# A change to a kernel

A Trainium2 kernel in raw Bass. Each change is traced through the code before it is run; then its result is given, and at the end why.

## The inputs

From the reference program:

~~~python
kernel_name = 'mk_prb_d2_jaxref_r4_862a79'
~~~

The reference program's inputs, by name, type and shape:

~~~text
L0_attn_x: float32 [2, 2048, 256]
L0_attn_Wqa: float32 [256, 64]
L0_attn_Wqb: float32 [64, 256]
L0_attn_Wkva: float32 [256, 32]
L0_attn_Wkvb: float32 [32, 128]
L0_attn_Wout: float32 [256, 256]
L0_attn_bout: float32 [256]
L0_ffn_Wg: float32 [256, 8]
L0_ffn_W_in: float32 [8, 256, 1024]
L0_ffn_W_out: float32 [8, 512, 256]
L1_attn_key_param: float32 [1, 32, 256]
L1_attn_Wq: float32 [256, 256]
L1_attn_bq: float32 [256]
L1_attn_Wk: float32 [256, 256]
L1_attn_bk: float32 [256]
L1_attn_Wv: float32 [256, 256]
L1_attn_bv: float32 [256]
L1_attn_Wo: float32 [256, 256]
L1_attn_bo: float32 [256]
L1_ffn_gate_w: float32 [8, 256]
L1_ffn_lb_bias: float32 [8]
L1_ffn_expert_gate_w: float32 [8, 128, 256]
L1_ffn_expert_up_w: float32 [8, 128, 256]
L1_ffn_expert_down_w: float32 [8, 256, 128]
L1_ffn_shared_gate_w: float32 [256, 256]
L1_ffn_shared_up_w: float32 [256, 256]
L1_ffn_shared_down_w: float32 [256, 256]
~~~

## The kernel

This version passes the check below. Parts that the changes do not touch are left out, as marked.

~~~python
from contextlib import ExitStack
import concourse.bass as bass
from concourse import mybir
F32 = mybir.dt.float32
F32R = mybir.dt.float32r
BF16 = mybir.dt.bfloat16
U32 = mybir.dt.uint32
ALU = mybir.AluOpType
ACT = mybir.ActivationFunctionType
AX = mybir.AxisListType
P = 128
B, S, E = 2, 2048, 256
NT = B * S
TILES = NT // P
EC = E // P
CH = 512
NCH = NT // CH
TPC = CH // P
H, KVH, D = 16, 4, 16
QL, KVL = 64, 32
NX, TOPK, F = 8, 2, 512
# ... lines 22 to 26 left out
LAT = QL + KVL
COMB = LAT + NX
NEG = -1.0e30
PARTS = 3
VW = 32
RUNS = ((0, 3), (3, 2), (5, 1))
STACK = 6 * D
HP = 2
HPAIRS = B * H // HP
TERMS = ((0, 0), (0, 1), (1, 0))
NQ = S // CH
QT = S // P
HEADS = B * H
def stack(d, q, k, n):
    head, cols = n % (H // HP) * HP, bass.ds(n // (H // HP) * S, S)
    for r, (g, m) in enumerate(RUNS):
        rows = slice(g * D, (g + m) * D)
        for h in range(HP):
            yield q[rows, h], d["q_parts"][0:m, bass.ds(head * D + h * D, D), cols].rearrange("a p n -> a p n")
        yield k[rows, :], d["k_parts"][r:r + 1, bass.ds(head // (H // KVH) * D, D), cols].to_broadcast([m, D, S])
def head_values(d, n):
    return d["v"][bass.ds(n // (H // HP) * NQ, NQ), bass.ds(n % (H // HP) // 2, 1)].rearrange("c o p n -> p (c o) n")
class Steps:
    def __init__(self, eng, sem):
        self.eng, self.sem, self.n = eng, sem, 0
    def did(self, ins):
        ins.then_inc(self.sem, 1)
        self.n += 1
    def all_done(self):
        self.eng.wait_ge(self.sem, self.n)
def latents(nc, d, s):
    with ExitStack() as ctx:
        def sb(name, shape, dt=F32):
            return ctx.enter_context(nc.sbuf_tensor(name, shape, dt))
        def pb(name, shape, dt=F32):
            return ctx.enter_context(nc.psum_tensor(name, shape, dt))
        def sem(name):
            return ctx.enter_context(nc.semaphore("lat_" + name))
        ident = s["ident"]
        logits = s["logits"]
        wcomb = sb("wcomb", [P, EC, COMB])
        wqb = sb("wqb", [QL, H * D])
        wqb_swap = sb("wqb_swap", [QL, H * D])
        wkvb = sb("wkvb", [LAT, KVH * D, 2])
        wk = sb("wk", [LAT, KVH * D])
        wk_swap = sb("wk_swap", [LAT, KVH * D])
# ... lines 73 to 79 stand in the diff
        var_eps = sb("var_eps", [P, TPC])
        std = sb("std", [P, TPC])
        rstd = sb("rstd", [P, TPC])
        xn = [sb(f"xn{u}", [P, TPC, E]) for u in range(2)]
        xnT = [sb(f"xnT{u}", [P, EC, CH]) for u in range(2)]
        comb = [sb(f"comb{u}", [COMB, CH]) for u in range(2)]
        by_cos = [sb(f"by_cos{k}", [P, CH]) for k in range(3)]
# ... lines 87 to 100 stand in the diff
        x_in = [sem(f"x_in{u}") for u in range(2)]
        stats_ready = sem("stats_ready")
        var_ready = sem("var_ready")
        std_ready = sem("std_ready")
        rstd_ready = sem("rstd_ready")
        xn_ready = sem("xn_ready")
        xn_out = [sem(f"xn_out{u}") for u in range(2)]
        xnT_made = sem("xnT_made")
        xnT_ready = sem("xnT_ready")
        comb_made = sem("comb_made")
        comb_ready = sem("comb_ready")
        vl_made = sem("vl_made")
        vl_ready = sem("vl_ready")
        v_filled = sem("v_filled")
        ident_in = sem("ident_in")
        v_out = [sem(f"v_out{u}") for u in range(2)]
        pair_made = sem("pair_made")
        pair_used = sem("pair_used")
        rot_ready = sem("rot_ready")
        high_ready = sem("high_ready")
# ... lines 121 to 236 stand in the diff
                (wcomb[:, :, LAT:COMB], d["Wg"].rearrange("(k p) n -> p k n", p=P)),
                (wqb[:], d["Wqb"]),
                (wkvb[QL:LAT], d["Wkvb"].rearrange("k (n two) -> k n two", two=2)),
            ):
                act.dma_start(dst, src).then_inc(weights_in, 16)
            std_of(0)
            act.wait_ge(weights_in, 16 * 5)
            q_pair = wqb[:].rearrange("k (n two) -> k n two", two=2)
            q_swap = wqb_swap[:].rearrange("k (n two) -> k n two", two=2)
            k_pair = wkvb[QL:LAT, :, 0].rearrange("k (n two) -> k n two", two=2)
            k_swap = wk_swap[QL:LAT].rearrange("k (n two) -> k n two", two=2)
            for dst, src in (
                (q_swap[:, :, 0], q_pair[:, :, 1]), (q_swap[:, :, 1], q_pair[:, :, 0]),
                (k_swap[:, :, 0], k_pair[:, :, 1]), (k_swap[:, :, 1], k_pair[:, :, 0]),
                (wk[QL:LAT], wkvb[QL:LAT, :, 0]), (wv[QL:LAT], wkvb[QL:LAT, :, 1]),
# ... lines 252 to 377 stand in the diff
            return ctx.enter_context(nc.sbuf_tensor("at_" + name, shape, dt))
        def pb(name, shape, dt=F32):
            return ctx.enter_context(nc.psum_tensor("at_" + name, shape, dt))
        def sem(name):
            return ctx.enter_context(nc.semaphore("at_" + name))
        attn, ident = s["attn"], s["ident"]
        NA, NB, NE_ = 3, 3, 20
        MR = PARTS
        HALF_T = QT // 2
        QKS = STACK + MR
        q = [s["q0"]] + [sb(f"q{i}", [QKS, HP, S], BF16) for i in range(1, 3)]
        k = [s["k0"]] + [sb(f"k{i}", [QKS, S], BF16) for i in range(1, 3)]
        vs = [sb(f"v{i}", [P, NQ, TPC, VW]) for i in range(3)]
        identb = sb("identb", [P, P], BF16)
        blank = sb("blank", [P, VW])
        hide = sb("hide", [P, CH])
        junk = [sb(f"junk{i}", [P, CH], BF16) for i in range(4)]
        piece_max = sb("piece_max", [P, HP, QT, NQ])
        neg_max = sb("neg_max", [P, HP, QT])
        neg_rest = sb("neg_rest", [P, HP, QT])
        max_parts = sb("max_parts", [P, 2, HP, MR, HALF_T], BF16)
        max_rows = [sb(f"max_rows{i}", [HP * MR * HALF_T, P], BF16) for i in range(2)]
        wt = [sb(f"wt{i}", [P, CH]) for i in range(NE_)]
        raw = [sb(f"raw{i}", [P, CH]) for i in range(2)]
        xrow = [[sb(f"xrow{i}{k}", [P, E]) for k in range(2)] for i in range(2)]
        KT = TOPK * TILES
        regions = [s["down"][:].rearrange("p a b -> p (a b)"), s["to_scores"][:].rearrange("p a b -> p (a b)"),
# ... lines 405 to 413 left out
        logits, gates = s["logits"], s["gates"]
# ... lines 415 to 426 left out
        pA = [pb(f"A{i}", [P, CH]) for i in range(NA)]
        pB = [pb(f"B{i}", [P, CH]) for i in range(NB)]
        pO = [pb(f"O{i}", [P, CH]) for i in range(2)]
# ... lines 430 to 458 left out
        Bp = [(j, kt, max(0, kt - 4 * j) * P) for j in range(NQ) for kt in range(4 * j + 4)]
# ... lines 460 to 462 left out
        END = [sum(1 for b in Bp if b[0] <= j) for j in range(NQ)]
# ... lines 464 to 479 left out
        def wait(eng, sm, v):
            if not isinstance(v, int) or v > 0:
                eng.wait_ge(sm, v)
# ... lines 483 to 486 left out
        def _(sp):
            sp.dma_start(hide[:], d["c_hide"]).then_inc(consts_in, 16)
            def load(n):
                wait(sp, wt_used, PER_B * (n - 2))
                for dst, src in stack(d, q[n % 3], k[n % 3], n):
                    sp.dma_start(dst, src).then_inc(heads_in[n % 3], 16)
                sp.dma_start(vs[n % 3][:].rearrange("p c t n -> p c (t n)"), head_values(d, n)).then_inc(heads_in[n % 3], 16)
            def max_store(n, half, copied):
                sp.wait_ge(a_used, copied)
                for h in range(HP):
                    rows = q[n % 3][STACK:QKS, h, half * S // 2:(half + 1) * S // 2]
                    sp.dma_start(rows.rearrange("a (t n) -> a t n", n=P),
                                 max_rows[half][h * MR * HALF_T:(h + 1) * MR * HALF_T, :]).then_inc(max_in[half], 16)
            sp.dma_start(vs[0][:].rearrange("p c t n -> p c (t n)"), head_values(d, 0)).then_inc(first_values, 16)
            load(1)
# ... lines 502 to 504 left out
            for n in range(HPAIRS):
                last = n == HPAIRS - 1
                max_store(n, 1, PER_A * HPAIRS + 2 if last else PER_A * (n + 1) + M1_SLOT + 2)
                if n + 2 < HPAIRS:
                    load(n + 2)
# ... lines 510 to 512 left out
        def _(pool):
# ... lines 514 to 522 left out
            def fetch(n):
                for w in range(2):
# ... lines 525 to 527 left out
                    pool.dma_start(xrow[n % 2][w][:], d["xn"][t * P:(t + 1) * P]).then_inc(xrow_in[n % 2], 16)
            def dispatch(n):
                pool.wait_ge(xrow_in[n % 2], 32 * (n // 2 + 1))
                for w in range(2):
                    for c in (2 * n + w, TILES + 2 * n + w):
                        pool.indirect_dma_start(
                            out=d["buf"], out_offset=bass.IndirectOffsetOnAxis(ap=s["slot_put"][:, c:c + 1], axis=0),
# ... lines 535 to 570 left out
        def _(act):
            def raw_copy(n, j):
                G = NQ * n + j
                act.wait_ge(wt_used, PER_B * n + HP * END[j])
                wait(act, oT_made, G - 1)
                act.copy(raw[j % 2][:], pO[j % 2][:]).then_inc(o_ready, 1)
            def round_(n, u, first):
                for p in range(NPC):
                    j, kt, q0 = Bp[p]
                    for h in range(HP):
# ... lines 581 to 583 left out
                        act.activation(wt[(HP * p + h) % NE_][:, q0:CH], pB_of(p, h, u)[:, q0:CH], ACT.Exp,
                                       scale=D ** -0.5).then_inc(wt_ready, 1)
                    for jj in range(NQ):
                        late = jj == NQ - 1
# ... lines 588 to 600 left out
            with act.Fori(1, HPAIRS // 2) as j:
                for u in range(2):
                    round_(2 * j + u, u, False)
            raw_copy(HPAIRS - 1, NQ - 1)
        @block.tensor
        def _(pe):
# ... lines 607 to 619 left out
            def piece_b(n, u, p, h):
# ... lines 621 to 627 left out
                pe.matmul(pB_of(p, h, u)[:, q0:CH], k[n % 3][:, kt * P:(kt + 1) * P],
                          q[n % 3][:, h, j * CH + q0:(j + 1) * CH], start=True, stop=True).then_inc(b_made, 1)
            def values(n, p4):
                pe.wait_ge(wt_ready, PER_B * n + HP * (p4 + VG))
                wait(pe, hidden, PER_D * n + DIAG[p4 + VG])
                j = Bp[p4][0]
                if Bp[p4][1] == 0:
                    wait(pe, o_kept, NQ * n + j - 1)
                for p in range(p4, p4 + VG):
                    kt, q0 = Bp[p][1:]
                    for h in range(HP):
                        rows = slice(VW * (2 * h + kt % 2), VW * (2 * h + kt % 2 + 1))
                        late = kt == 1 and q0 > 0
                        if late:
                            pe.matmul(pO[j % 2][rows, 0:q0], blank[:], wt[(HP * p4 + h) % NE_][:, 0:q0],
                                      start=True, stop=False)
                        pe.matmul(pO[j % 2][rows, q0:CH], vs[n % 3][:, kt // TPC, kt % TPC, :],
                                  wt[(HP * p + h) % NE_][:, q0:CH], start=kt < 2 and not late,
                                  stop=kt >= 4 * j + 2).then_inc(wt_used, 1)
            def turn(n, j):
                G = NQ * n + j
                pe.wait_ge(o_ready, G + 1)
                for t in range(TPC):
                    ins = pe.transpose(pX_of(j)[:, t, :], raw[j % 2][:, t * P:(t + 1) * P], ident[:])
                ins.then_inc(oT_made, 1)
# ... lines 653 to 686 left out
            for p in range(NPC):
                for h in range(HP):
                    piece_a(0, p, h)
                if p == M1_AT:
                    pe.wait_ge(a_made, M1_SLOT)
                    pe.sem_inc(a_made, 2)
# ... lines 693 to 703 left out
        def _(dve):
            dve.memset(blank[:], 0.0).then_inc(filled, 1)
            dve.memset(piece_max[:], NEG).then_inc(filled, 1)
            dve.tensor_copy(identb[:], ident[:]).then_inc(filled, 1)
# ... lines 708 to 711 left out
            def choose(p):
                if p < TILES // 2:
                    for t in (2 * p, 2 * p + 1):
                        dve.max(top[:, t], logits[:, t]).then_inc(route_step, 1)
                elif p < TILES:
                    dve.wait_ge(route_step, 2 * (p - TILES // 2) + 2)
                    for t in (2 * p - TILES, 2 * p - TILES + 1):
                        dve.max_index(top_at[:, t], top[:, t], logits[:, t]).then_inc(route_step, 1)
                elif p == 32:
                    dve.tensor_tensor(shifted, logits[:], over_experts(top[:, :, 0]), ALU.subtract).then_inc(route_step, 1)
# ... lines 722 to 736 left out
            def place(p):
# ... lines 738 to 742 left out
                elif COUNT_AT < p <= COUNT_AT + NX:
# ... lines 744 to 746 left out
                    dve.tensor_tensor_scan(by_expert(run_count)[:, :, e], ones, by_expert(tile_count)[:, :, e],
                                           0.0, ALU.mult, ALU.add).then_inc(route_step, 1)
# ... lines 749 to 754 left out
                elif p == 23:
                    dve.wait_ge(route_step, 81)
                    dve.tensor_tensor(run_count, tile_before, chosen, ALU.mult).then_inc(route_step, 1)
# ... lines 758 to 760 left out
                elif p == 25:
                    dve.wait_ge(route_step, 83)
                    dve.tensor_scalar(within, loc, float(CAP), None, ALU.is_lt).then_inc(route_step, 1)
                    dve.tensor_scalar(drop, loc, float(CAP), FAR, ALU.is_ge, ALU.mult).then_inc(route_step, 1)
                    dve.scalar_tensor_tensor(slot, expert.rearrange("p k t -> p (k t)"), float(CAP), loc,
                                             ALU.mult, ALU.add).then_inc(route_step, 1)
# ... lines 767 to 780 left out
                elif p == 31:
                    dve.wait_ge(route_step, 92)
                    for k in range(TOPK):
                        dve.tensor_tensor(prob[:, k], top_shift[:, k], inv, ALU.mult).then_inc(route_step, 1)
                elif p == 32:
                    dve.wait_ge(route_step, 94)
                    dve.tensor_tensor(kept, prob.rearrange("p k t -> p (k t)"), within, ALU.mult).then_inc(route_step, 1)
# ... lines 788 to 796 left out
                elif p == 36:
                    dve.wait_ge(route_step, 98)
                    for k in range(TOPK):
                        dve.tensor_tensor(gates[:, k], kept[:, k * TILES:(k + 1) * TILES], inv_denom,
                                          ALU.mult).then_inc(route_step, 1)
# ... lines 802 to 837 left out
            def keep(n, j):
                dve.wait_ge(oT_made, NQ * n + j + 1)
                dst = attn[:, n // (H // HP) * QT + j * TPC:n // (H // HP) * QT + (j + 1) * TPC,
                           n % (H // HP) * HP:n % (H // HP) * HP + HP, :]
                src = pX_of(j).rearrange("p t (h a n) -> p t h n a", h=HP, n=VW)[:, :, :, 0:D + 1, :]
                dve.tensor_reduce(dst, src, AX.X, ALU.add).then_inc(o_kept, 1)
# ... lines 844 to 868 left out
            for p in range(NPC):
                for h in range(HP):
                    maximum(0, p, h)
                if p == M1_AT:
                    dve.wait_ge(a_used, M1_SLOT)
                    dve.sem_inc(a_used, 2)
# ... lines 875 to 881 left out
def layer1_weights(nc, d, s):
    with ExitStack() as ctx:
        def sb(name, shape, dt=F32):
            return ctx.enter_context(nc.sbuf_tensor("lw_" + name, shape, dt))
        def pb(name, shape, dt=F32):
            return ctx.enter_context(nc.psum_tensor("lw_" + name, shape, dt))
        def sem(name):
            return ctx.enter_context(nc.semaphore("lw_" + name))
        ident = s["ident"]
# ... lines 891 to 898 left out
        wv = sb("wv", [P, EC, E])
# ... lines 900 to 920 left out
        turned = sem("turned")
# ... lines 922 to 939 left out
        def _(sp):
# ... lines 941 to 946 left out
            ):
                sp.dma_start(dst, src, allow_slow_non_contiguous=True).then_inc(small_in, 16)
            for e in range(MLPS):
                i = e % NW
                if e >= NW:
                    sp.wait_ge(turned, 2 * (e - NW + 1))
                if e < NX:
                    gate, up, down = d["expert_gate_w"][e], d["expert_up_w"][e], d["expert_down_w"][e]
                else:
                    part = slice((e - NX) * I1, (e - NX + 1) * I1)
                    gate, up, down = d["shared_gate_w"][part], d["shared_up_w"][part], d["shared_down_w"][:, part]
                sp.dma_start(gate_n[i][:], gate).then_inc(mlp_in[i], 16)
                sp.dma_start(up_n[i][:], up).then_inc(mlp_in[i], 16)
                sp.dma_start(down_n[i][:], halves(down)).then_inc(mlp_in[i], 16)
        @block.tensor
        def _(pe):
            st = Steps(pe, pe_step)
            def mlp(e):
# ... lines 965 to 969 left out
                for k in range(EC):
                    cols = slice(k * P, (k + 1) * P)
                    pe.transpose(pG[b][:, k, :], gate_n[i][:, cols], ident[:])
                    ins = pe.transpose(pG[b][:, EC + k, :], up_n[i][:, cols], ident[:])
                ins.then_inc(turned, 1)
                for k in range(EC):
                    ins = pe.transpose(pD[b][:, k, :], down_n[i][:, k, :], ident[:])
                ins.then_inc(turned, 1)
# ... lines 978 to 1019 left out
        def _(act):
            for e in range(MLPS):
                act.wait_ge(turned, 2 * e + 2)
                act.copy(s["gate_up0"][:, e], pG[e % 2][:]).then_inc(kept, 1)
                act.copy(s["down"][:, e], pD[e % 2][:].rearrange("p k n -> p (k n)")).then_inc(kept, 1)
        @block.gpsimd
        def _(pool):
            pool.memset(s["unsel"][:], 0.0).then_inc(neg_made, 1)
            for g in range(NQ):
                pool.wait_ge(neg_made, g + 1)
                rows = slice(32 * g, 32 * g + NX)
                pool.tensor_scalar(s["neg_rows"][:, g], ident[:, rows].unsqueeze(2).to_broadcast([P, NX, P]), NEG, None,
                                   ALU.mult).then_inc(neg_made, 1)
        @block.vector
        def _(dve):
            st = Steps(dve, dve_step)
            def low(e):
                dve.wait_ge(kept, 2 * e + 1)
                dve.tensor_tensor(s["gate_up1"][:, e], pG[e % 2][:], s["gate_up0"][:, e].bitcast(F32),
                                  ALU.subtract).then_inc(low_kept, 1)
# ... lines 1040 to 1063 left out
            st.did(dve.tensor_tensor(s["values"][:], values4[:].rearrange("p (g n) -> p g n", g=4),
                                     diag_v[:].rearrange("p a n -> p (a n)").unsqueeze(1).to_broadcast([P, 4, 4 * D]),
                                     ALU.mult))
# ... lines 1067 to 1079 left out
def experts(nc, d, s):
    with ExitStack() as ctx:
        def sb(name, shape, dt=F32):
            return ctx.enter_context(nc.sbuf_tensor("ex_" + name, shape, dt))
        def pb(name, shape, dt=F32):
            return ctx.enter_context(nc.psum_tensor("ex_" + name, shape, dt))
        def sem(name):
            return ctx.enter_context(nc.semaphore("ex_" + name))
# ... lines 1088 to 1092 left out
        ident = s["ident"]
# ... lines 1094 to 1125 left out
        def one(ap, m):
            return ap[bass.ds(m, 1)].rearrange("o p t e -> (o p) t e")
        def wait(eng, sm, v):
            if not isinstance(v, int) or v > 0:
                eng.wait_ge(sm, v)
# ... lines 1131 to 1142 left out
        ROUNDS = NX // 2
# ... lines 1144 to 1151 left out
        def _(sp):
            def weights(e):
                wait(sp, w_low, CUTS * e)
                sp.dma_start(raw_in[:], one(win, e)).then_inc(w_loaded, 16)
                sp.dma_start(raw_out[:], one(wout, e)).then_inc(w_loaded, 16)
            def rows(m, i):
                wait(sp, xT_made, m - 1)
                sp.dma_start(x[i][:], one(rows_in, m)).then_inc(x_loaded[i], 16)
# ... lines 1160 to 1173 left out
        def _(pe):
            def turn(m, i):
                pe.wait_ge(x_loaded[i], 16 * (m // 2 + 1))
                wait(pe, xT_low, m)
                for t in range(RT):
                    for k in range(EC):
                        ins = pe.transpose(pXT[:, k, t * P:(t + 1) * P], x[i][:, t, k * P:(k + 1) * P], ident[:])
                ins.then_inc(xT_made, 1)
            def hidden(m, i, w, f):
                wait(pe, h_ready, FC * m + f - 3)
                for a in range(2):
                    terms = [(k, *q) for k in range(EC) for q in TERMS]
                    for n, (k, wq, xq) in enumerate(terms):
                        cols = slice(a * F + f * P, a * F + (f + 1) * P)
# ... lines 1188 to 1228 left out
        def _(act):
# ... lines 1230 to 1232 left out
            def high(m, i, f):
                act.wait_ge(h_ready, FC * m + f + 1)
                act.copy(hT[i][0][:, f, :], h[i][:, f, :]).then_inc(h_high, 1)
# ... lines 1236 to 1246 left out
            def cut(e, w, q):
                raw, parts = pieces(w)[q][0], pieces(w)[q][1:]
# ... lines 1249 to 1278 left out
        def _(dve):
# ... lines 1280 to 1282 left out
            def cut(e, w, q):
                raw, high, low = pieces(w)[q]
# ... lines 1285 to 1305 left out
def mixing(nc, d, s):
    with ExitStack() as ctx:
        def sb(name, shape, dt=F32):
            return ctx.enter_context(nc.sbuf_tensor("mx_" + name, shape, dt))
        def pb(name, shape, dt=F32):
            return ctx.enter_context(nc.psum_tensor("mx_" + name, shape, dt))
        def sem(name):
            return ctx.enter_context(nc.semaphore("mx_" + name))
        ident = s["ident"]
# ... lines 1315 to 1318 left out
        at = [sb(f"at{u}", [P, 2, E]) for u in range(2)]
# ... lines 1320 to 1326 left out
        stats = sb("stats", [P, 2, 6])
        carrier = sb("carrier", [P, 1])
        mean_var = sb("mean_var", [P, 2, 2])
        var_eps = sb("var_eps", [P, 2])
        std = sb("std", [P, 2])
        rstd = sb("rstd", [P, 2])
        over_sum = sb("over_sum", [P, TILES, H])
        xn = [sb(f"xn{u}", [P, 2, E]) for u in range(2)]
        xnT = [sb(f"xnT{u}", [P, EC, 2 * P]) for u in range(2)]
        pA = [pb(f"A{u}", [P, EC, 2 * P]) for u in range(2)]
        pW = [pb(f"W{u}", [P, 2, E]) for u in range(2)]
        pT = [pb(f"T{u}", [P, EC, 2 * P]) for u in range(2)]
        pL = [pb(f"L{u}", [P, 2, NX]) for u in range(2)]
        consts_in = sem("consts_in")
        x_in = [sem(f"x_in{u}") for u in range(2)]
# ... lines 1342 to 1348 left out
        sums = sem("sums")
# ... lines 1350 to 1353 left out
        xnT_made = sem("xnT_made")
        xnT_ready = sem("xnT_ready")
# ... lines 1356 to 1358 left out
        STEPS = TILES // 2
        ROUNDS = STEPS // 2
        x_rows = d["x"].rearrange("b (t w p) e -> (b t) p w e", p=P, w=2)
        xb_rows = d["x1b"].rearrange("(t w p) e -> t p w e", p=P, w=2)
        def wait(eng, sm, v):
            if not isinstance(v, int) or v > 0:
                eng.wait_ge(sm, v)
        def one(ap, t):
            return ap[bass.ds(t, 1)].rearrange("o p w e -> (o p) w e")
        def rounds(eng, tile):
            for t in range(2):
                tile(t, t)
            with eng.Fori(1, ROUNDS) as j:
                for u in range(2):
                    tile(2 * j + u, u)
# ... lines 1374 to 1447 left out
        def _(act):
            def turned(t, u):
                act.wait_ge(aT_made, t + 1)
                wait(act, w_made, t - 1)
                act.copy(aT[u][:], pA[u][:]).then_inc(aT_ready, 1)
            def rest(t, u):
# ... lines 1454 to 1460 left out
                dst = d["x1nT"][:, :, bass.ds(t * 2 * P, 2 * P)].rearrange("k p n -> p k n")
# ... lines 1462 to 1479 left out
        def _(dve):
# ... lines 1481 to 1530 left out
            def logits(t, u):
                dve.wait_ge(logits_made, t + 1)
                dve.tensor_copy(s["logits"][:, bass.ds(2 * t, 2), :], pL[u][:]).then_inc(logits_ready, 1)
# ... lines 1534 to 1552 left out
def weighting(nc, d, s):
    with ExitStack() as ctx:
        def sb(name, shape, dt=F32):
            return ctx.enter_context(nc.sbuf_tensor("wg_" + name, shape, dt))
        def sem(name):
            return ctx.enter_context(nc.semaphore("wg_" + name))
# ... lines 1559 to 1567 left out
        both = sb("both", [P, TILES])
# ... lines 1569 to 1574 left out
        sums = sb("sums", [P, 2, NX])
# ... lines 1576 to 1589 left out
        after = {}
# ... lines 1591 to 1596 left out
        def _(sp):
# ... lines 1598 to 1600 left out
            for b in range(B):
                cols = slice(b * S, (b + 1) * S)
# ... lines 1603 to 1610 left out
            st.did(dve.tensor_tensor(biased[:], s["logits"][:], over_tiles(bias[:]), ALU.add))
# ... lines 1612 to 1657 left out
                dve.tensor_scalar(s["down"][:, e], s["down"][:, e], mean[:, e:e + 1], None, ALU.mult).then_inc(dve_scaled, 1)
        @block.scalar
        def _(act):
# ... lines 1661 to 1664 left out
            for t in range(TILES):
                c = t // TPC
                rows = slice(32 * (c % NQ), 32 * (c % NQ) + NX)
                cols = slice((c // NQ * TPC + t % TPC) * P, (c // NQ * TPC + t % TPC + 1) * P)
# ... lines 1669 to 1684 left out
def layer1(nc, d, s):
    with ExitStack() as ctx:
        def sb(name, shape, dt=F32):
            return ctx.enter_context(nc.sbuf_tensor("l1_" + name, shape, dt))
        def pb(name, shape, dt=F32):
            return ctx.enter_context(nc.psum_tensor("l1_" + name, shape, dt))
        def sem(name):
            return ctx.enter_context(nc.semaphore("l1_" + name))
        ident = s["ident"]
# ... lines 1694 to 1756 left out
        def wait(eng, sm, v):
            if v > 0:
                eng.wait_ge(sm, v)
        block = ctx.enter_context(nc.Block())
        @block.sync
        def _(sp):
            sp.dma_start(z[1][:].rearrange("p t n -> p (t n)"), d["c_seg"]).then_inc(consts_in, 16)
            sp.dma_start(inv_k[:], d["c_inv_k"]).then_inc(consts_in, 16)
            def load(c):
# ... lines 1766 to 1776 left out
        def _(pe):
            def scores(c, t):
# ... lines 1779 to 1782 left out
                for k in range(EC):
                    cols = xT[:, k, c // NQ * S:(c // NQ + 1) * S].rearrange("p (r j) -> p j r", j=QT)
# ... lines 1785 to 1787 left out
            def turn(c, t):
                if t == 0:
                    pe.wait_ge(over_ready, c + 1)
                    pe.wait_ge(z_ready, TPC * min(NCH, c + 2))
                wait(pe, wT_ready, TPC * c + t)
                for g in range(4):
                    ins = pe.transpose(pZ[:, g * P:(g + 1) * P], z[c % 2][:, t, g * P:(g + 1) * P], ident[:])
                ins.then_inc(wT_made, 1)
# ... lines 1796 to 1824 left out
            def down(c, i):
# ... lines 1826 to 1852 left out
        def _(act):
            def turned(c, t):
                act.wait_ge(wT_made, TPC * c + t + 1)
                wait(act, ao_made, TPC * c + t - 1)
                act.activation(wT[t % 2][:].rearrange("p g n -> p (g n)"), pZ[:], ACT.Relu).then_inc(wT_ready, 1)
# ... lines 1858 to 1885 left out
        def _(dve):
# ... lines 1887 to 1891 left out
            def sort(c, step):
# ... lines 1893 to 1898 left out
                low, high = sv[:, :, 0:half], sv[:, :, half:size]
# ... lines 1900 to 1933 left out
            def low(c):
                dve.wait_ge(x_high, c + 1)
                wait(dve, up_made, MLPS * (c - 1))
                dve.tensor_tensor(xp[c % 2][:, 1], xT[:, :, c * CH:(c + 1) * CH], xp[c % 2][:, 0].bitcast(F32),
                                  ALU.subtract).then_inc(x_low, 1)
            def result(c):
                dve.wait_ge(base_in[c % 2], 16 * (c // 2 + 1))
                dve.wait_ge(down_made, MLPS * (c + 1))
                for q in range(PD):
                    rows = sumy[c % 2][:, 2 * q:2 * q + 2, :]
# ... lines 1944 to 1965 left out
def finish(nc, d, s):
    with ExitStack() as ctx:
        def sb(name, shape, dt=F32):
            return ctx.enter_context(nc.sbuf_tensor("fi_" + name, shape, dt))
        def pb(name, shape, dt=F32):
            return ctx.enter_context(nc.psum_tensor("fi_" + name, shape, dt))
        def sem(name):
            return ctx.enter_context(nc.semaphore("fi_" + name))
        ident = s["ident"]
# ... lines 1975 to 1979 left out
        pT = [pb(f"T{u}", [P, EC, 2 * P]) for u in range(2)]
# ... lines 1981 to 1989 left out
        STEPS = TILES // 2
        ROUNDS = STEPS // 2
        part_rows = d["partial"].rearrange("(t w p) e -> t p w e", p=P, w=2)
        out_rows = d["out"].rearrange("b (t w p) e -> (b t) p w e", p=P, w=2)
        def wait(eng, sm, v):
            if not isinstance(v, int) or v > 0:
                eng.wait_ge(sm, v)
        def one(ap, t):
            return ap[bass.ds(t, 1)].rearrange("o p w e -> (o p) w e")
# ... lines 1999 to 2018 left out
            def turn(t, u):
                pe.wait_ge(head_ready, t + 1)
                wait(pe, hT_ready, t - 1)
                for k in range(EC):
                    for w in range(2):
                        ins = pe.transpose(pT[u][:, k, w * P:(w + 1) * P], head[u][:, w, k * P:(k + 1) * P], ident[:])
                ins.then_inc(hT_made, 1)
# ... lines 2026 to 2044 left out
            def copy(t, u):
                act.wait_ge(hT_made, t + 1)
                wait(act, o_made, t - 1)
                act.copy(hT[u][:], pT[u][:]).then_inc(hT_ready, 1)
# ... lines 2049 to 2133 left out
    at = np.arange(P)
# ... lines 2135 to 2166 left out
~~~

## The check

Each version is built for the chip and then run in the instruction-level simulator with its race detector on. The run must end, and the outputs must be finite and agree with the reference within bounds. A version can fail by a data race, a semaphore race, a deadlock, NaN or inf, wrong values, a read of memory that it has not written, or a refusal by the build. The simulator fills memory that was never written with NaN and refuses most reads of bytes that still belong to an earlier tile.

## Change 1, to the kernel above

~~~diff
--- before.py
+++ after.py
@@ -73,7 +73,7 @@
         wv = sb("wv", [LAT, KVH * D])
         cos = sb("cos", [P, S])
         sin = sb("sin", [P, S])
-        x = [sb(f"x{u}", [P, TPC, E]) for u in range(2)]
+        x = [s["down"][:, u * TPC:(u + 1) * TPC] for u in range(2)]
         stats = sb("stats", [P, TPC, 6])
         carrier = sb("carrier", [P, 1])
         mean_var = sb("mean_var", [P, TPC, 2])
@@ -87,14 +87,14 @@
         by_sin = [sb(f"by_sin{k}", [P, CH]) for k in range(3)]
         rot = [sb(f"rot{k}", [P, CH]) for k in range(3)]
         rest = [sb(f"rest{k}", [P, CH]) for k in range(3)]
-        parts = [sb(f"parts{k}", [P, PARTS, CH], BF16) for k in range(3)]
+        parts = [[sb(f"parts{k}{u}", [P, PARTS, CH], BF16) for u in range(2)] for k in range(3)]
         vtok = [sb(f"vtok{u}", [P, KVH, TPC, VW]) for u in range(2)]
         pT = pb("pT", [P, EC, CH])
         pC = pb("pC", [COMB, CH])
         pR = [pb(f"pR{m}", [P, 2, CH]) for m in range(2)]
         pM = pb("pM", [P, 512])
         pV = pM[:, 0:TPC * KVH * D].rearrange("p (t n) -> p t n", t=TPC)
-        pL = pT[:, 0, 0:TPC * NX].rearrange("p (t n) -> p t n", t=TPC)
+        pL = pM[:, TPC * KVH * D:TPC * (KVH * D + NX)].rearrange("p (t n) -> p t n", t=TPC)
         weights_in = sem("weights_in")
         tables_in = sem("tables_in")
         swapped = sem("swapped")
@@ -121,116 +121,113 @@
         rest_ready = sem("rest_ready")
         mid_ready = sem("mid_ready")
         low_ready = sem("low_ready")
-        parts_out = [sem(f"parts_out{k}") for k in range(3)]
+        parts_out = [sem(f"parts_out{u}") for u in range(2)]
         PAIRS = 3
         ROUNDS = NCH // 2
         x_rows = d["x"].rearrange("b (c t p) e -> (b c) p t e", t=TPC, p=P)
         xn_rows = d["xn"].rearrange("(c t p) e -> c p t e", t=TPC, p=P)
-        def one(ap, c):
-            return ap[bass.ds(c, 1)].rearrange("o p t e -> (o p) t e")
-        def rounds(eng, chunk):
-            with eng.Fori(0, ROUNDS - 2) as j:
-                for u in range(2):
-                    chunk(2 * j + u, u, 4)
-            for c in range(NCH - 4, NCH):
-                chunk(c, c % 2, NCH - 1 - c)
+        def wait(eng, sm, v):
+            if v > 0:
+                eng.wait_ge(sm, v)
         def rows_of(k):
             return P if k < 2 else KVH * D
         block = ctx.enter_context(nc.Block())
         @block.sync
         def _(sp):
-            sp.dma_start(x[0][:], x_rows[0]).then_inc(x_in[0], 16)
+            sp.dma_start(x[0], x_rows[0]).then_inc(x_in[0], 16)
             sp.dma_start(ident[:], d["c_ident"]).then_inc(ident_in, 16)
-            sp.dma_start(x[1][:], x_rows[1]).then_inc(x_in[1], 16)
+            sp.dma_start(x[1], x_rows[1]).then_inc(x_in[1], 16)
             sp.dma_start(cos[:], d["c_cos"]).then_inc(tables_in, 16)
             sp.dma_start(sin[:], d["c_sin"]).then_inc(tables_in, 16)
-            for u in range(2):
-                sp.sem_inc(xn_out[u], 16)
-                sp.sem_inc(v_out[u], 16)
-            for k in range(PAIRS):
-                sp.sem_inc(parts_out[k], 16)
-            def xn_store(c, u, load):
+            def xn_store(c):
+                u = c % 2
                 sp.wait_ge(xn_ready, 4 * c + 4)
-                if load:
-                    sp.dma_start(x[u][:], one(x_rows, c + 2)).then_inc(x_in[u], 16)
-                sp.dma_start(one(xn_rows, c), xn[u][:]).then_inc(xn_out[u], 16)
-            def chunk(c, u, behind):
-                if behind >= 2:
-                    xn_store(c + 2, u, behind == 4)
-                sp.wait_ge(vl_ready, 2 * c + 4)
-                sp.dma_start(d["v"][bass.ds(c, 1)].rearrange("o h p n -> p (o h) n"),
+                if c + 2 < NCH:
+                    sp.dma_start(x[u], x_rows[c + 2]).then_inc(x_in[u], 16)
+                sp.dma_start(xn_rows[c], xn[u][:]).then_inc(xn_out[u], 16)
+            def v_store(c):
+                u = c % 2
+                sp.wait_ge(vl_ready, 2 * c + 2)
+                sp.dma_start(d["v"][c].rearrange("h p n -> p h n"),
                              vtok[u][:].rearrange("p h t n -> p h (t n)")).then_inc(v_out[u], 16)
-                for k in range(PAIRS):
-                    sp.wait_ge(low_ready, PAIRS * c + k + 1)
-                    dst = d["q_parts"][:, k * P:(k + 1) * P] if k < 2 else d["k_parts"]
-                    sp.dma_start(dst[:, :, bass.ds(c * CH, CH)].rearrange("a p n -> p a n"),
-                                 parts[k][0:rows_of(k)]).then_inc(parts_out[k], 16)
-                if isinstance(c, int) and c < NCH - 1:
-                    first_heads(c - NQ)
+            def parts_store(c, k):
+                sp.wait_ge(low_ready, PAIRS * c + k + 1)
+                dst = d["q_parts"][:, k * P:(k + 1) * P] if k < 2 else d["k_parts"]
+                sp.dma_start(dst[:, :, c * CH:(c + 1) * CH].rearrange("a p n -> p a n"),
+                             parts[k][c % 2][0:rows_of(k)]).then_inc(parts_out[c % 2], 16)
             def first_heads(r):
-                for k in range(PAIRS):
-                    sp.wait_ge(parts_out[k], 16 * (NQ + 1))
+                for u in range(2):
+                    sp.wait_ge(parts_out[u], 16 * PAIRS * NQ // 2)
                 for i, (dst, src) in enumerate(stack(d, s["q0"], s["k0"], 0)):
                     if i // (HP + 1) == r:
                         sp.dma_start(dst, src).then_inc(s["heads_in"][0], 16)
             for c in range(2):
-                xn_store(c, c, True)
-            rounds(sp, chunk)
+                xn_store(c)
+            for c in range(NCH):
+                parts_store(c, 0)
+                v_store(c)
+                if c + 2 < NCH:
+                    xn_store(c + 2)
+                for k in range(1, PAIRS):
+                    parts_store(c, k)
+                if NQ <= c < NCH - 1:
+                    first_heads(c - NQ)
             for u in range(2):
-                sp.wait_ge(xn_out[u], 16 * (ROUNDS + 1))
-                sp.wait_ge(v_out[u], 16 * (ROUNDS + 1))
-            for k in range(PAIRS):
-                sp.wait_ge(parts_out[k], 16 * (NCH + 1))
+                sp.wait_ge(xn_out[u], 16 * ROUNDS)
+                sp.wait_ge(v_out[u], 16 * ROUNDS)
+                sp.wait_ge(parts_out[u], 16 * PAIRS * ROUNDS)
         @block.gpsimd
         def _(pool):
             def turned(c, k):
-                pool.wait_ge(pair_used, 2 * (PAIRS * c + k) + 6)
+                pool.wait_ge(pair_used, 2 * (PAIRS * c + k) + 2)
+                wait(pool, high_ready, PAIRS * (c - 1) + k + 1)
                 rows = rows_of(k)
                 pool.tensor_tensor(rot[k][0:rows], by_cos[k][0:rows], by_sin[k][0:rows], ALU.add).then_inc(rot_ready, 1)
             def left(c, k):
                 pool.wait_ge(high_ready, PAIRS * c + k + 1)
+                wait(pool, low_ready, PAIRS * (c - 1) + k + 1)
                 rows = rows_of(k)
-                pool.tensor_tensor(rest[k][0:rows], rot[k][0:rows], parts[k][0:rows, 0],
+                pool.tensor_tensor(rest[k][0:rows], rot[k][0:rows], parts[k][c % 2][0:rows, 0],
                                    ALU.subtract).then_inc(rest_ready, 1)
-            def chunk(c, u, behind):
+            for c in range(NCH):
                 turned(c, 0)
-                for k in range(1, PAIRS):
-                    turned(c, k)
-                    left(c, k - 1)
-                left(c, PAIRS - 1)
-            rounds(pool, chunk)
+                left(c, 0)
+                turned(c, 1)
+                turned(c, 2)
+                left(c, 1)
+                left(c, 2)
         @block.scalar
         def _(act):
             def std_of(c):
                 act.wait_ge(var_ready, 5 * c + 5)
                 act.activation(std[:], var_eps[:], ACT.Sqrt).then_inc(std_ready, 1)
-            def xnT_copy(c, u):
+            def xnT_copy(c):
                 act.wait_ge(xnT_made, c + 1)
-                act.copy(xnT[u][:, 0], pT[:, 0]).then_inc(xnT_ready, 1)
-                act.copy(xnT[u][:, 1], pT[:, 1]).then_inc(xnT_ready, 1)
-            def comb_copy(c, u):
+                for k in range(EC):
+                    act.copy(xnT[c % 2][:, k], pT[:, k]).then_inc(xnT_ready, 1)
+            def comb_copy(c):
                 act.wait_ge(comb_made, c + 1)
-                act.copy(comb[u][:], pC[:]).then_inc(comb_ready, 1)
+                act.copy(comb[c % 2][:], pC[:]).then_inc(comb_ready, 1)
             def high(c, k):
                 act.wait_ge(rot_ready, PAIRS * c + k + 1)
-                act.wait_ge(parts_out[k], 16 * (c + 1))
-                act.copy(parts[k][0:rows_of(k), 0], rot[k][0:rows_of(k)]).then_inc(high_ready, 1)
+                wait(act, parts_out[c % 2], 16 * PAIRS * (c // 2))
+                act.copy(parts[k][c % 2][0:rows_of(k), 0], rot[k][0:rows_of(k)]).then_inc(high_ready, 1)
             def mid(c, k):
                 act.wait_ge(rest_ready, PAIRS * c + k + 1)
-                act.copy(parts[k][0:rows_of(k), 1], rest[k][0:rows_of(k)]).then_inc(mid_ready, 1)
-            def chunk(c, u, behind):
+                act.copy(parts[k][c % 2][0:rows_of(k), 1], rest[k][0:rows_of(k)]).then_inc(mid_ready, 1)
+            def chunk(c):
+                if c + 1 < NCH:
+                    xnT_copy(c + 1)
                 high(c, 0)
-                if behind:
-                    xnT_copy(c + 1, 1 - u)
+                mid(c, 0)
                 high(c, 1)
-                mid(c, 0)
-                if behind:
-                    comb_copy(c + 1, 1 - u)
+                if c + 1 < NCH:
+                    comb_copy(c + 1)
                 high(c, 2)
+                if c + 2 < NCH:
+                    std_of(c + 2)
                 mid(c, 1)
-                if behind >= 2:
-                    std_of(c + 2)
-                mid(c, PAIRS - 1)
+                mid(c, 2)
             for dst, src in (
                 (wcomb[:, :, 0:QL], d["Wqa"].rearrange("(k p) n -> p k n", p=P)),
                 (wcomb[:, :, QL:LAT], d["Wkva"].rearrange("(k p) n -> p k n", p=P)),
@@ -252,126 +249,124 @@
             ):
                 act.copy(dst, src).then_inc(swapped, 1)
             std_of(1)
-            xnT_copy(0, 0)
-            comb_copy(0, 0)
-            rounds(act, chunk)
+            xnT_copy(0)
+            comb_copy(0)
+            for c in range(NCH):
+                chunk(c)
         @block.tensor
         def _(pe):
-            def turn(c, u):
+            def turn(c):
                 pe.wait_ge(xn_ready, 4 * c + 4)
-                pe.wait_ge(xnT_ready, 2 * c + 2)
-                if not isinstance(c, int) or c:
-                    pe.wait_ge(vl_ready, 2 * c)
+                wait(pe, xnT_ready, 2 * c)
                 for t in range(TPC):
                     for k in range(EC):
-                        ins = pe.transpose(pT[:, k, t * P:(t + 1) * P], xn[u][:, t, k * P:(k + 1) * P], ident[:])
+                        ins = pe.transpose(pT[:, k, t * P:(t + 1) * P], xn[c % 2][:, t, k * P:(k + 1) * P], ident[:])
                 ins.then_inc(xnT_made, 1)
-            def combined(c, u):
-                pe.wait_ge(xnT_ready, 2 * c + 4)
-                pe.wait_ge(comb_ready, c + 1)
+            def combined(c):
+                pe.wait_ge(xnT_ready, 2 * c + 2)
+                wait(pe, comb_ready, c)
                 for k in range(EC):
-                    ins = pe.matmul(pC[:], wcomb[:, k, :], xnT[u][:, k, :], start=(k == 0), stop=(k == EC - 1))
+                    ins = pe.matmul(pC[:], wcomb[:, k, :], xnT[c % 2][:, k, :], start=(k == 0), stop=(k == EC - 1))
                 ins.then_inc(comb_made, 1)
-            def pair(c, u, k):
-                n, m = PAIRS * c + k, (PAIRS * u + k) % 2
-                pe.wait_ge(pair_used, 2 * n + 2)
+            def pair(c, k):
+                n = PAIRS * c + k
+                wait(pe, pair_used, 2 * n - 2)
                 for a in range(2):
                     w = (wqb, wqb_swap)[a][:, k * P:(k + 1) * P] if k < 2 else (wk, wk_swap)[a][QL:LAT]
                     rows = slice(0, QL) if k < 2 else slice(QL, LAT)
-                    ins = pe.matmul(pR[m][0:rows_of(k), a], w, comb[u][rows, :], start=True, stop=True)
+                    ins = pe.matmul(pR[n % 2][0:rows_of(k), a], w, comb[c % 2][rows, :], start=True, stop=True)
                 ins.then_inc(pair_made, 1)
-            def v_and_logits(c, u):
-                pe.wait_ge(vl_ready, 2 * c + 2)
+            def v_and_logits(c):
+                wait(pe, vl_ready, 2 * c)
                 for t in range(TPC):
-                    pe.matmul(pV[:, t, :], comb[u][QL:LAT, t * P:(t + 1) * P], wv[QL:LAT, :], start=True, stop=True)
+                    pe.matmul(pV[:, t, :], comb[c % 2][QL:LAT, t * P:(t + 1) * P], wv[QL:LAT, :], start=True, stop=True)
                 for t in range(TPC):
                     cols = slice(t * P, (t + 1) * P)
-                    ins = pe.transpose(pL[:, t, :], comb[u][LAT:COMB, cols], ident[LAT:COMB, LAT:COMB])
+                    ins = pe.transpose(pL[:, t, :], comb[c % 2][LAT:COMB, cols], ident[LAT:COMB, LAT:COMB])
                 ins.then_inc(vl_made, 1)
-            def chunk(c, u, behind):
-                pe.wait_ge(comb_ready, c + 2)
-                pair(c, u, 0)
-                pair(c, u, 1)
-                if behind:
-                    turn(c + 1, 1 - u)
-                pair(c, u, 2)
-                if behind:
-                    combined(c + 1, 1 - u)
-                v_and_logits(c, u)
-            pe.sem_inc(xnT_ready, 2)
-            pe.sem_inc(comb_ready, 1)
-            pe.sem_inc(vl_ready, 2)
-            pe.sem_inc(pair_used, 4)
             pe.wait_ge(ident_in, 16)
-            turn(0, 0)
+            turn(0)
             pe.wait_ge(weights_in, 16 * 5)
-            combined(0, 0)
+            combined(0)
             pe.wait_ge(swapped, 6)
-            rounds(pe, chunk)
+            for c in range(NCH):
+                pe.wait_ge(comb_ready, c + 1)
+                pair(c, 0)
+                if c + 1 < NCH:
+                    turn(c + 1)
+                pair(c, 1)
+                pair(c, 2)
+                if c + 1 < NCH:
+                    combined(c + 1)
+                v_and_logits(c)
         @block.vector
         def _(dve):
-            def statistics(c, u, x_loads):
-                dve.wait_ge(x_in[u], 16 * x_loads)
+            def statistics(c):
+                dve.wait_ge(x_in[c % 2], 16 * (c // 2 + 1))
                 for t in range(TPC):
-                    dve.bn_stats(stats[:, t], x[u][:, t]).then_inc(stats_ready, 1)
+                    dve.bn_stats(stats[:, t], x[c % 2][:, t]).then_inc(stats_ready, 1)
             def variances(c):
                 dve.wait_ge(stats_ready, 4 * c + 4)
+                wait(dve, xn_ready, 4 * c)
                 dve.memset(carrier[:], 0.0)
                 for t in range(TPC):
                     dve.bn_aggr(mean_var[:, t], stats[:, t]).then_inc(var_ready, 1)
                 dve.wait_ge(var_ready, 5 * c + 4)
                 dve.tensor_scalar(var_eps[:], mean_var[:, :, 1], LN_EPS, None, ALU.add).then_inc(var_ready, 1)
-            def normalise(c, u, x_loads):
+            def normalise(c):
                 dve.wait_ge(std_ready, c + 1)
                 dve.reciprocal(rstd[:], std[:]).then_inc(rstd_ready, 1)
                 dve.wait_ge(rstd_ready, c + 1)
-                dve.wait_ge(xn_out[u], 16 * x_loads)
+                wait(dve, xn_out[c % 2], 16 * (c // 2))
+                wait(dve, xnT_made, c - 1)
                 for t in range(TPC):
-                    dve.tensor_scalar(xn[u][:, t], x[u][:, t], mean_var[:, t, 0:1], rstd[:, t:t + 1],
+                    dve.tensor_scalar(xn[c % 2][:, t], x[c % 2][:, t], mean_var[:, t, 0:1], rstd[:, t:t + 1],
                                       ALU.subtract, ALU.mult).then_inc(xn_ready, 1)
-            def products(c, u, k):
-                n, m = PAIRS * c + k, (PAIRS * u + k) % 2
+            def products(c, k):
+                n = PAIRS * c + k
                 rows = rows_of(k)
-                at = bass.ds(c % NQ * CH, CH)
+                at = slice(c % NQ * CH, (c % NQ + 1) * CH)
                 dve.wait_ge(pair_made, n + 1)
-                dve.tensor_tensor(by_cos[k][0:rows], pR[m][0:rows, 0], cos[0:rows, at], ALU.mult).then_inc(pair_used, 1)
-                dve.tensor_tensor(by_sin[k][0:rows], pR[m][0:rows, 1], sin[0:rows, at], ALU.mult).then_inc(pair_used, 1)
+                wait(dve, rot_ready, n - PAIRS + 1)
+                dve.tensor_tensor(by_cos[k][0:rows], pR[n % 2][0:rows, 0], cos[0:rows, at], ALU.mult).then_inc(pair_used, 1)
+                dve.tensor_tensor(by_sin[k][0:rows], pR[n % 2][0:rows, 1], sin[0:rows, at], ALU.mult).then_inc(pair_used, 1)
             def low(c, k):
                 dve.wait_ge(mid_ready, PAIRS * c + k + 1)
-                dve.tensor_tensor(parts[k][0:rows_of(k), 2], rest[k][0:rows_of(k)], parts[k][0:rows_of(k), 1],
+                dve.tensor_tensor(parts[k][c % 2][0:rows_of(k), 2], rest[k][0:rows_of(k)], parts[k][c % 2][0:rows_of(k), 1],
                                   ALU.subtract).then_inc(low_ready, 1)
-            def chunk(c, u, behind):
-                products(c, u, 0)
-                products(c, u, 1)
-                products(c, u, 2)
-                ahead = behind >= 2
+            def values(c):
+                dve.wait_ge(vl_made, c + 1)
+                wait(dve, v_out[c % 2], 16 * (c // 2))
+                dve.tensor_copy(vtok[c % 2][:, :, :, 0:D],
+                                pV.rearrange("p t (h n) -> p h t n", h=KVH)).then_inc(vl_ready, 1)
+                dve.tensor_copy(logits[:, c * TPC:(c + 1) * TPC, :], pL).then_inc(vl_ready, 1)
+            def chunk(c):
+                ahead = c + 2 < NCH
+                products(c, 0)
                 if ahead:
-                    statistics(c + 2, u, c // 2 + 2)
-                low(c, 0)
+                    statistics(c + 2)
+                products(c, 1)
+                products(c, 2)
                 if ahead:
                     variances(c + 2)
+                low(c, 0)
+                values(c)
+                if ahead:
+                    normalise(c + 2)
                 low(c, 1)
-                if ahead:
-                    normalise(c + 2, u, c // 2 + 2)
                 low(c, 2)
-                dve.wait_ge(vl_made, c + 1)
-                dve.wait_ge(v_out[u], 16 * (c // 2) + 16)
-                dve.tensor_copy(vtok[u][:, :, :, 0:D],
-                                pV.rearrange("p t (h n) -> p h t n", h=KVH)).then_inc(vl_ready, 1)
-                dve.tensor_copy(logits[:, bass.ds(c * TPC, TPC), :], pL).then_inc(vl_ready, 1)
             for u in range(2):
                 dve.memset(vtok[u][:], 0.0).then_inc(v_filled, 1)
                 dve.wait_ge(v_filled, 2 * u + 1)
                 dve.memset(vtok[u][:, :, :, D:D + 1], 1.0).then_inc(v_filled, 1)
             dve.wait_ge(v_filled, 4)
             for c in range(2):
-                statistics(c, c, 1)
-                if c:
-                    dve.wait_ge(xn_ready, 4 * c)
+                statistics(c)
                 variances(c)
-                normalise(c, c, 1)
+                normalise(c)
             dve.wait_ge(tables_in, 32)
-            rounds(dve, chunk)
+            for c in range(NCH):
+                chunk(c)
 def attention(nc, d, s):
     with ExitStack() as ctx:
         def sb(name, shape, dt=F32):
~~~

### Trace

1. The diff, hunk by hunk.
 - Hunk 1: `x` stops being two buffers and becomes two views of `s["down"]`, entries 0:4 and 4:8.
 - Hunk 2: `parts` doubles to `parts[k][u]`. `pL` moves from `pT` to `pM` columns 256:288.
 - Hunk 3: `parts_out` is now indexed by chunk parity. The dynamic loops become Python loops, every priming `sem_inc` goes, and counts are rewritten on sync, gpsimd and scalar. SP, Pool and ACT get a new order.
 - Hunk 4: the same for tensor and vector, with new waits on `xn_ready`, `xnT_made` and `rot_ready`. `values` moves before `normalise`.

2. Is `s["down"]` a legal home for x? The line `act.copy(s["down"][:, e], pD[e % 2][:].rearrange("p k n -> p (k n)"))` gives entries of EC*128 = 256 columns, which is E. `e` runs past NX = 8 (`if e < NX ... else`), so 0:8 exists. The slice is [128, 4, 256], matching `x_rows[c]`. The dtype line is left out. A float32r destination would make the SP load a casting DMA, which the Trainium skill (DMA page) allows from GpSimd only. In printed code `s["gate_up0"]` is read with `.bitcast(F32)`, while `tensor_scalar(s["down"][:, e], s["down"][:, e], ...)` and the attention regions use `s["down"]` bare. That points to F32 without proving it.

3. Who else touches those bytes? `attention` lists them as scratch in `regions`, and `layer1_weights` fills them. Both are other phases with their own blocks. Each x load is waited on by `statistics`, so none is in flight at the end. Space: x frees 8 KiB and `parts` adds three times 3 KiB, a growth of 1 KiB. The total cannot be formed.

4. x reuse. `xn_store(c)` waits for `xn_ready` 4c+4, then loads chunk c+2 into x[c%2]. `statistics(c)` is older on the vector queue, and its `stats_ready` is waited for before `normalise(c)`. The load for c=2 brings x_in[0] to 32, and `statistics(2)` waits for 16*(1+1) = 32. For c=7 the wait is 64, after loads 1, 3, 5 and 7. Closed.

5. PSUM: `pV` is columns 0:256 and `pL` is 256:4*(64+8) = 288, so both fit one 2 KiB bank. Can a transpose into `pL` spoil `pV`? The flag clears bits, not data, and every `pV` matmul is its own start/stop group, so nothing accumulates later. `v_and_logits(c)` waits for `vl_ready` 2c, both copies of chunk c-1, so no PE write meets a DVE read. With `pL` out of `pT`, the dropped `vl_ready` wait in `turn` guards nothing. `turn(c+1)` waits for `xnT_ready` 2c+2, both copies of chunk c.

6. pR: pair n waits for `pair_used` 2n-2, the products of pair n-2, which used the same pR[n%2]. n=2 waits for 2; n=23 waits for 44, products 0 to 21. Across a chunk edge, n=3 uses pR[1], last used by n=1, and waits for 4. Closed.

7. Product buffers. `products` waits for `rot_ready` n-2: at c=1, k=0 that is 1, meaning `turned(0,0)` has read by_cos[0]. `turned(c,k)` waits for `pair_used` 2(3c+k)+2, both products. It rewrites rot[k] after `high_ready` 3(c-1)+k+1. `left(c-1,k)`, the other reader, is covered by the `pair_used` wait: `products(c,k)` comes after `low(c-1,k)` on DVE, which waited for `mid_ready`, and `mid(c-1,k)` had waited for the `rest_ready` of `left(c-1,k)`. `left(c,k)` rewrites rest[k] after `low_ready` 3(c-1)+k+1. That low waited on `mid_ready`, so ACT's read is covered too. Each counter is raised in k order 0, 1, 2 on its engine, so the index arithmetic holds under the new orders.

8. parts: `high(c,k)` waits for `parts_out[c%2]` 48*(c//2). At c=2 that is 48, all three stores of chunk 0; at c=7 it is 144, chunks 1, 3 and 5. Could a store of chunk c fill the count falsely? `parts_store(c,0)` needs `low_ready` 3c+1, which follows `high(c,0)`, which already waited for the full count. No. `mid` and `low` inherit that order, and the old readers precede the stores.

9. `first_heads` waits for 16*3*4/2 = 96 on both parities: chunks 0 and 2, and chunks 1 and 3. At c=4, chunk 4 stores may be in flight on parity 0, but `high(4,0)` had required 96 there before they were issued. At c=5 parity 1 is in the same position through `high(5,0)`. The calls come at c=4, 5, 6, giving r=0, 1, 2, so all nine transfers are issued.

10. Normalisation. `variances(c)` waits for `xn_ready` 4c before rewriting mean_var. The var_ready waits 5c+4 and 5c+5 fit four `bn_aggr` plus one add. rstd and std are rewritten only after chunk c-1 has finished, through the same wait. `normalise(c)` waits for `xn_out[c%2]` 16*(c//2), the store of c-2, and `xnT_made` c-1, which is `turn(c-2)`. For c=2 these are 16 and 1. Closed.

11. xnT, comb and vtok. `xnT_copy(c+1)` overwrites the buffer of c-1; ACT had waited for `comb_made` c+1 in `comb_copy(c)`. `comb_copy(c+1)` overwrites comb read by `v_and_logits(c-1)`, which lies before `combined(c+1)` on PE, where matmuls complete in program order as the Trainium skill (TensorE page) states. `values(c)` waits for `v_out` 16*(c//2), and `v_store(c)` for `vl_ready` 2c+2, now without the priming 2.

12. Is there a cycle? In chunk c PE runs pair 0, `turn(c+1)` (xn from DVE chunk c-1), then pair 1. Pair 2 needs products 0. DVE reaches `variances(c+2)` before `low(c,0)`. `mid(c,0)` needs `left(c,0)`, now right after `turned(c,0)` on Pool, and `high(c,0)`. `values(c)` needs `combined(c+1)` and `v_and_logits(c)`, fed by `xnT_copy(c+1)` at the head of ACT's chunk. `normalise(c+2)` needs `std_of(c+2)`, behind `high(c,2)`; that needs `turned(c,2)`, whose products are done. `mid(c,1)` follows and feeds `low(c,1)`.

13. SP order: `parts_store(c,0)`, `v_store(c)`, `xn_store(c+2)`, stores 1 and 2 matches DVE's low 0, values, normalise, low 1, low 2. `high(c,·)` needs stores of chunk c-2 only. At c=0 `xn_store(2)` issues the x load for chunk 4, awaited in DVE chunk 2. In the last two chunks the `c + 2 < NCH` guards agree on SP, ACT and DVE, and `c + 1 < NCH` agrees on PE and ACT. The final waits are 64, 64 and 192, matching four chunks per parity. No cycle.

14. Weighing: no fault found in counts, reuse or order. The riskiest new access is the SP load into `s["down"]`; its reuse is closed by `sp.wait_ge(xn_ready, 4 * c + 4)`. Its dtype and the moment of its allocation remain unprinted. The forecast is a pass, with a build refusal there as the residual risk.

Verdict before the run: it passes the check (chance of passing: 87 in 100).

### Result

The version failed with a data race.

~~~text
PsumBankConflict: PSUM bank conflict (core 0): PE WRITE(pM) and the earlier PE WRITE(pM) both use PSUM bank 7, partitions 0-31, and nothing orders them: the earlier instruction is PE instruction #30 and engine PE is only synchronized with PE instructions through #20. PSUM collision: two Tensor Engine matmuls from different row tiles (stationary operands at SBUF partitions 64 and 96, tiling mode 32x128) write the same PSUM bank quadrant (partitions 0-127 and 0-127) without ordering. The PE array runs different row tiles of one tiling mode concurrently; on trn2 this is NRT error 1004 (PSUM_COLLISION) at 4 or more fp32 columns per matmul and silently wrong sums at 1-2 columns.
Prior Instruction I-530 :  PE Matmult out=[dt.float32@pM_set+192:[[512, 128], [1, 64]]] in=[dt.float32@wv_set+4096:[[64, 32], [1, 64]], dt.float32@comb0_set+33152:[[512, 32], [1, 128]]] start_tensor_calc=True stop_tensor_calc=True tile_size=(32, 128) tile_position=(64, 0) 
Current Instruction I-531 :  PE Matmult out=[dt.float32@pM_set+256:[[512, 128], [1, 8]]] in=[dt.float32@s_ident_set+12384:[[128, 8], [1, 8]], dt.float32@comb0_set+49152:[[512, 8], [1, 128]]] start_tensor_calc=True stop_tensor_calc=True is_transpose=True tile_size=(32, 128) tile_position=(96, 0) 
~~~

## Trying a fix

Two Tensor Engine writes meet in PSUM bank 7, `pM`. I-530 is a `pV` matmul with stationary rows `QL:LAT`, partitions 64 to 95, tile_position (64, 0). I-531 is the first `pL` transpose, at offset 256, with rows from `LAT`, tile_position (96, 0). `v_and_logits` has no wait between its two loops, and queue order does not keep different row tiles of one tiling mode apart. The changed `pL = pM[...]` line set it off: disjoint columns still share a bank. A repair can separate the banks or order the writes. `pT`, `pC`, both `pR` and `pM` fill all eight banks, so `pL` returns to `pT`, already drained because `combined(c+1)` waits for `xnT_ready`. `turn` then needs its `vl_ready` wait back, unprimed: 2c-2. `pair` also changes row tiles, but reuse of its bank waits for `pair_used`.

~~~diff
--- before.py
+++ after.py
@@ -95,5 +95,5 @@
         pM = pb("pM", [P, 512])
         pV = pM[:, 0:TPC * KVH * D].rearrange("p (t n) -> p t n", t=TPC)
-        pL = pM[:, TPC * KVH * D:TPC * (KVH * D + NX)].rearrange("p (t n) -> p t n", t=TPC)
+        pL = pT[:, 0, 0:TPC * NX].rearrange("p (t n) -> p t n", t=TPC)
         weights_in = sem("weights_in")
         tables_in = sem("tables_in")
@@ -259,4 +259,5 @@
                 pe.wait_ge(xn_ready, 4 * c + 4)
                 wait(pe, xnT_ready, 2 * c)
+                wait(pe, vl_ready, 2 * c - 2)
                 for t in range(TPC):
                     for k in range(EC):
~~~

The `pV` and `pL` writes now use different banks. `turn(c)` follows `v_and_logits(c-2)`, whose two copies bring `vl_ready` to 2c-2. DVE makes those copies in `values(c-2)`, before the `normalise(c)` that `turn(c)` already awaits, so no cycle arises. PSUM and SBUF totals stay the same. The remaining risk is a later fault in the rewritten counts or the reuse of `s["down"]`, since the first run stopped early; a pass is likely. Chance of passing: 87 in 100.

The patched version passed the check.

The pass confirms that the two-bank layout and the rewritten counts satisfy the check; the patched version was not run on a chip. The `pL` hunk cures the fault and gives up only the move of `pL` into `pM`. The `vl_ready` hunk was not tested alone. It repeats an order that `xn_ready` already implies, since DVE issues `values(c-2)` before `normalise(c)`, so "needs" overstates it. The last chunk has no `combined(c+1)`; there `combined(c)` has already waited for the copies that drain `pT`.

## Why change 1 failed

The deciding rule is in the Trainium skill's PSUM page: different row tiles of one tiling mode must not write one bank and quadrant unordered. It measured error 1004 at 4 or more fp32 columns, so on a chip both writes lie in the range that reports it. Before the change, `pL` lay in `pT`, apart from the `pV` writes, and `turn` waited for `vl_ready` before overwriting it.

The trace in hindsight. Step 5 went wrong in taking a transpose into `pL` to be harmless to `pV`. Its "both fit one 2 KiB bank" and "no PE write meets a DVE read" hold, but it tested only bank capacity, cleared bits and PE against DVE, and passed over two TensorE writes to disjoint columns of one bank. `QL:LAT` and `LAT:COMB`, both in the printed `v_and_logits`, give the row tiles away.

Step 11 cites program-order completion of matmuls. That serves its read of `comb`, but it does not stop matmuls of different row tiles of one tiling mode from overlapping, as the TensorE page describes.

Step 14's "no fault found in counts, reuse or order" falls with step 5, and it ranked the SP load into `s["down"]` as the riskiest access instead. The build accepted that load, and the patched version passed with it. The 1 KiB growth of step 3, the 96 and nine transfers of step 9 and the 192 of step 13 hold. The absence of a cycle in step 12 agrees with the patched version's pass.

To carry over. When a change moves a PSUM view into another tensor's bank, list the stationary operands' start partitions for every TensorE write to that bank. Unordered writes from different row tiles of one tiling mode can collide in one bank and quadrant even on disjoint columns.
